# A change to a kernel

A Trainium2 kernel in raw Bass. Each change is traced through the code before it is run; then its result is given, and at the end why.

## The inputs

The reference program's inputs, by name, type and shape:

~~~text
x: float32 [3125, 256]
src: int32 [50000]
dst: int32 [50000]
edge_type_16: int32 [50000]
edge_weight1: float32 [50000, 1]
L0_gnn_w1: float32 [16, 128, 2, 2]
L0_gnn_loop_w1: float32 [256, 256]
L0_gnn_b1: float32 [256]
L0_gnn_w2: float32 [16, 128, 2, 2]
L0_gnn_loop_w2: float32 [256, 256]
L0_gnn_b2: float32 [256]
L0_ffn_Wr: float32 [256, 8]
L0_ffn_br: float32 [8]
L0_ffn_W1: float32 [8, 256, 256]
L0_ffn_b1: float32 [8, 256]
L0_ffn_g1: float32 [8, 256]
L0_ffn_be1: float32 [8, 256]
L0_ffn_m1: float32 [8, 256]
L0_ffn_v1: float32 [8, 256]
L0_ffn_W2: float32 [8, 256, 256]
L0_ffn_b2: float32 [8, 256]
L0_ffn_g2: float32 [8, 256]
L0_ffn_be2: float32 [8, 256]
L0_ffn_m2: float32 [8, 256]
L0_ffn_v2: float32 [8, 256]
L0_ffn_Wo: float32 [8, 256, 256]
L0_ffn_bo: float32 [8, 256]
L1_gnn_W1: float32 [256, 256]
L1_gnn_b1: float32 [256]
L1_gnn_W2: float32 [256, 256]
L1_gnn_att_src: float32 [256]
L1_gnn_att_dst: float32 [256]
L1_gnn_b2: float32 [256]
L1_ffn_Wr: float32 [256, 8]
L1_ffn_br: float32 [8]
L1_ffn_W1: float32 [8, 256, 512]
L1_ffn_b1: float32 [8, 512]
L1_ffn_W2: float32 [8, 512, 256]
L1_ffn_b2: float32 [8, 256]
L1_ffn_gamma: float32 [256]
L1_ffn_beta: float32 [256]
L2_gnn_W_self: float32 [256, 256]
L2_gnn_W_neigh: float32 [256, 256]
L2_ffn_Wg: float32 [256, 8]
L2_ffn_bg: float32 [8]
L2_ffn_W1: float32 [8, 256, 1024]
L2_ffn_b1: float32 [8, 1024]
L2_ffn_W2: float32 [8, 1024, 256]
L2_ffn_b2: float32 [8, 256]
L3_gnn_W1: float32 [256, 256]
L3_gnn_a1_src: float32 [4, 64]
L3_gnn_a1_dst: float32 [4, 64]
L3_gnn_b1: float32 [256]
L3_gnn_ln_g: float32 [256]
L3_gnn_ln_b: float32 [256]
L3_gnn_W2: float32 [256, 256]
L3_gnn_a2_src: float32 [1, 256]
L3_gnn_a2_dst: float32 [1, 256]
L3_gnn_b2: float32 [256]
L3_ffn_attention_mask: float32 [8, 1, 1, 256]
L3_ffn_wr: float32 [256, 1]
L3_ffn_br: float32 [1]
L3_ffn_w1: float32 [256, 1024]
L3_ffn_b1: float32 [1024]
L3_ffn_w2: float32 [1024, 256]
L3_ffn_b2: float32 [256]
~~~

## The kernel

This version passes the check below. Parts that the changes do not touch are left out, as marked.

~~~python
from contextlib import ExitStack
import numpy as np
import concourse.bass as bass
from concourse import mybir
ALU = mybir.AluOpType
ACT = mybir.ActivationFunctionType
AX = mybir.AxisListType.X
F32 = mybir.dt.float32
BF16 = mybir.dt.bfloat16
I32 = mybir.dt.int32
U32 = mybir.dt.uint32
P = 128
D = 256
DC = D // P
N = 3125
NPT = 125
NT = N // NPT
NPAD = NT * P
E = 50000
# ... lines 20 to 29 stand in the diff
BIG = float(2 ** 100)
MAXK = 32
# ... lines 32 to 38 stand in the diff
    def __call__(self, ins):
        ins.then_inc(self.sem, 1)
        self.n += 1
        self.eng.wait_ge(self.sem, self.n)
def hold(eng, sem, count):
    eng.wait_ge(sem, count)
    eng.sem_inc(Net.passed[eng.engine], 1)
def start(eng, *sems):
    for sem in sems:
        eng.sem_inc(sem, 1)
def ahead(eng, sem, count):
    hold(eng, sem, count + 1)
class LoopChain:
    def __init__(self, eng, sem, i, per):
        self.eng, self.sem, self.i, self.per, self.n = eng, sem, i, per, 0
    def __call__(self, ins):
        ins.then_inc(self.sem, 1)
        self.n += 1
        hold(self.eng, self.sem, self.i * self.per + self.n)
    def all(self, steps):
# ... lines 59 to 61 left out
        hold(self.eng, self.sem, self.i * self.per + self.n)
    def end(self):
# ... lines 64 to 73 left out
            def _(sp):
                for sem in self.sems:
                    sp.sem_clear(sem)
    def sb(self, name, shape, dt=F32):
        return self.ctx.enter_context(self.nc.sbuf_tensor(f"{self.tag}_{name}", shape, dt))
    def sem(self, name):
        self.sems.append(self.ctx.enter_context(self.nc.semaphore(f"{self.tag}_{name}")))
        return self.sems[-1]
# ... lines 82 to 87 left out
def floor125(chain, v, q, tmp, qi, x):
    chain(v.tensor_scalar(qi, x, -62.0, 1.0 / NPT, ALU.add, ALU.mult))
    chain(v.tensor_copy(q, qi))
    chain(v.scalar_tensor_tensor(out=tmp, in0=q, scalar=-float(NPT), in1=x, op0=ALU.mult, op1=ALU.add))
    chain(v.scalar_tensor_tensor(out=q, in0=tmp, scalar=float(NPT), in1=q, op0=ALU.is_ge, op1=ALU.add))
    chain(v.tensor_scalar(tmp, tmp, 0.0, -1.0, ALU.is_lt, ALU.mult))
    chain(v.tensor_tensor(q, q, tmp, ALU.add))
def setup(K):
    nc = K.nc
    with Phase(nc, "setup") as ph:
        loaded, iota_done, consts = ph.sem("loaded"), ph.sem("iota_done"), ph.sem("consts")
        zeroed = ph.sem("zeroed")
        irow = ph.sb("irow", [P, P], I32)
        icol = ph.sb("icol", [P, 1], I32)
        block = ph.block()
        @block.gpsimd
        def _(pool):
            pool.iota(irow[:, :], [[1, P]], base=0, channel_multiplier=0).then_inc(iota_done, 1)
            pool.iota(icol[:, :], [[0, 1]], base=0, channel_multiplier=1).then_inc(iota_done, 1)
# ... lines 107 to 112 stand in the diff
            dve.tensor_copy(K.row_b[:, :], irow[:, :]).then_inc(consts, 1)
            dve.memset(K.ones[:, :], 1.0).then_inc(consts, 1)
            dve.wait_ge(consts, 4)
            dve.tensor_scalar(K.ident[:, :], K.row_f[:, :], K.col_f[:, 0:1], None, ALU.is_equal).then_inc(consts, 1)
            dve.tensor_scalar(K.ident_b[:, :], K.row_f[:, :], K.col_f[:, 0:1], None, ALU.is_equal).then_inc(consts, 1)
            dve.tensor_scalar(K.before[:, :], K.row_f[:, :], K.col_f[:, 0:1], None, ALU.is_gt).then_inc(consts, 1)
        @block.sync
        def _(sp):
            x_rows = K.inp["x"].rearrange("(t p) d -> p t d", p=NPT)
            sp.wait_ge(zeroed, 1)
            sp.dma_start(K.x[0:112, :, :], x_rows[0:112]).then_inc(loaded, 16)
            sp.dma_start(K.x[112:NPT, :, :], x_rows[112:NPT]).then_inc(loaded, 16)
            sp.wait_ge(loaded, 32)
def sort_edges(K, rec, addr):
    nc = K.nc
    with Phase(nc, "sort") as ph:
        loaded, filled, defaults = ph.sem("loaded"), ph.sem("filled"), ph.sem("defaults")
        step, sums, iota_done = ph.sem("step"), ph.sem("sums"), ph.sem("iota_done")
# ... lines 131 to 133 left out
        dst, src, bkt, rank, tmp, tmp2, one = (
# ... lines 135 to 138 left out
        tiles, ends, offs = ph.sb("tiles", [P, NT]), ph.sb("ends", [P, NT]), ph.sb("offs", [P, NT])
        tiles_i = ph.sb("tiles_i", [P, NT], I32)
# ... lines 141 to 144 left out
        block = ph.block()
        tail = E - (P - 1) * EC
        ps_tot = K.ps[:, 0, 0:NT]
# ... lines 148 to 162 left out
        def _(pool):
            pool.iota(kt_i[:, :], [[1, KT]], base=0, channel_multiplier=0).then_inc(iota_done, 1)
            pool.iota(ecol_i[:, :], [[1, EC]], base=0, channel_multiplier=0).then_inc(iota_done, 1)
            pool.iota(bnum_i[:, :], [[1, NT]], base=0, channel_multiplier=0).then_inc(iota_done, 1)
        @block.tensor
        def _(pe):
            pe.wait_ge(placed, 1)
            pe.matmul(ps_tot, K.ones[:, :], rowtot[:, 0, :], start=True, stop=True).then_inc(sums, 1)
            pe.matmul(ps_before, K.before[:, :], rowtot[:, 0, :], start=True, stop=True).then_inc(sums, 1)
        @block.vector
        def _(dve):
# ... lines 174 to 194 left out
            link(dve.scalar_tensor_tensor(out=rec[:, :, 0], in0=rec[:, :, 1], scalar=float(R), in1=tmp[:, :],
                                          op0=ALU.mult, op1=ALU.add))
            link(dve.scalar_tensor_tensor(out=rec[:, :, 2], in0=bkt[:, :], scalar=-float(NPT), in1=dst[:, :],
                                          op0=ALU.mult, op1=ALU.add))
            link(dve.tensor_copy(rec[:, :, 3], w[:, :]))
            with dve.Fori(0, NT // UN) as i:
# ... lines 201 to 203 left out
                turn.all([dve.tensor_tensor_scan(scan[:, u, :], one[:, :], mine[:, u, :], 0.0, ALU.mult, ALU.add)
                          for u in range(UN)])
                turn.all([dve.tensor_copy(rowtot[:, 0, bass.ds(i * UN, UN)], scan[:, :, EC - 1])]
                         + [dve.tensor_tensor(mine[:, u, :], mine[:, u, :], scan[:, u, :], ALU.mult) for u in range(UN)])
                for u in range(UN):
                    turn(dve.tensor_tensor(rank[:, :], rank[:, :], mine[:, u, :], ALU.add))
# ... lines 210 to 218 stand in the diff
            link(dve.tensor_tensor(offs[:, :], offs[:, :], ps_before, ALU.add))
            with dve.Fori(0, NT // UN) as i:
                turn = LoopChain(dve, lstep2, i, 2 * UN)
# ... lines 222 to 225 left out
                turn.end()
            link(dve.tensor_copy(ti[:, :], rank[:, :]))
            link(dve.tensor_scalar(ti[:, :], ti[:, :], 7, None, ALU.logical_shift_right))
            link(dve.tensor_copy(tmp[:, :], ti[:, :]))
            link(dve.scalar_tensor_tensor(out=rank[:, :], in0=tmp[:, :], scalar=-float(P), in1=rank[:, :],
                                          op0=ALU.mult, op1=ALU.add))
            link(dve.scalar_tensor_tensor(out=rank[:, :], in0=rank[:, :], scalar=float(KT), in1=tmp[:, :],
                                          op0=ALU.mult, op1=ALU.add))
            link(dve.tensor_scalar(ecol[:, :], ecol[:, :], float(KT * P), None, ALU.add))
            link(dve.scalar_tensor_tensor(out=tmp[:, :], in0=bkt[:, :], scalar=float(NT), in1=ecol[:, :],
# ... lines 236 to 239 left out
            with dve.Fori(0, NT - 1) as b:
                hold(dve, step, link.n + b)
                dve.scalar_tensor_tensor(out=dt[:, :], in0=kt[:, :], scalar=ends[:, bass.ds(b, 1)], in1=dt[:, :],
# ... lines 243 to 248 stand in the diff
        step, turned, copied, stored = (ph.sem(n) for n in ("step", "turned", "copied", "stored"))
        loaded, taken = ph.sem("loaded"), ph.sem("taken")
        s_last, s_last_t, s_last_of, s_counted = (ph.sem(n) for n in ("last", "last_t", "last_of", "counted"))
        rec_sb = ph.sb("rec_sb", [P, KT, 4])
        last = ph.sb("last", [NT, KT], BF16)
        whole, src_p = ph.sb("whole", [P, KT], I32), ph.sb("src_p", [P, KT])
        out = ph.sb("out", [CB, 2, 4, P], BF16)
        block = ph.block()
# ... lines 257 to 286 left out
        def _(pe):
            pe.wait_ge(taken, 4)
            pe.wait_ge(step, 4)
            for i, rows in enumerate((src_p, K.slot_dst)):
                for c in range(4):
                    pe.transpose(K.ps[0:CB, i * 4 + c, 0:P], rows[:, c * CB:(c + 1) * CB], K.ident[:, :]).then_inc(turned, 1)
# ... lines 293 to 302 left out
        def _(sp):
            slots = K.rec_dram[0:KT * P, :].rearrange("(p k) c -> p k c", p=P)
            sp.dma_start(rec_sb[:, :, :], slots).then_inc(loaded, 16)
            sp.wait_ge(copied, 8)
            for i in range(2):
                sp.dma_start(K.pair_rows[i].rearrange("(c k) e -> k c e", k=CB), out[:, i, :, :]).then_inc(stored, 16)
            sp.wait_ge(stored, 32)
# ... lines 310 to 312 left out
def relation_tables(K, tag, w_name, loop_name, pre, pre_steps, norm, scatter=None):
    nc = K.nc
    with Phase(nc, tag) as ph:
        loaded, prep, dchain = ph.sem("loaded"), ph.sem("prep"), ph.sem("dchain")
        s_pre, s_tr, s_xt, s_mm = ph.sem("pre"), ph.sem("tr"), ph.sem("xt"), ph.sem("mm")
# ... lines 318 to 327 left out
        s_var, s_rstd, s_free = ph.sem("var"), ph.sem("rstd"), ph.sem("free")
        if scatter is not None:
            scattered = ph.by_rows("scattered", 2)
        block = ph.block()
# ... lines 332 to 336 left out
        def _(sp):
# ... lines 338 to 344 left out
            with sp.Fori(0, NT // UN) as it:
# ... lines 346 to 352 left out
                sp.sem_inc(s_free, 1)
# ... lines 354 to 399 left out
        def _(act):
            start(act, s_xt, ev_act)
            with act.Fori(0, NT // UN) as it:
# ... lines 403 to 405 left out
                for u in range(UN):
# ... lines 407 to 410 left out
                    act.copy(xt[:, u, :, :], ps_t[u % 2].rearrange("p (c f) -> p c f", c=DC)).then_inc(s_xt, 1)
# ... lines 412 to 421 left out
            def _(pool):
                for j in range(EC):
                    pool.indirect_dma_start(K.rec_dram, bass.IndirectOffsetOnAxis(addr[:, j:j + 1], 0),
                                            rec[:, j, :], None).then_inc(scattered[j % 2], 16)
        @block.tensor
        def _(pe):
# ... lines 428 to 430 left out
            with pe.Fori(0, NT // UN) as it:
                for u in range(UN):
# ... lines 433 to 439 left out
                    for q in range(NQ - 1):
# ... lines 441 to 445 left out
                        pe.matmul(K.ps[:, banks[q % 4], :], xt[:, u, c, :],
                                  diag[:, c, rg * 4:rg * 4 + 4, :].rearrange("p r f -> p (r f)"),
                                  start=True, stop=True).then_inc(s_mm, 1)
                    for c in range(DC):
                        mm = pe.matmul(K.ps[:, 6, 0:D], xt[:, u, c, :], w_loop[:, c, :], start=c == 0, stop=c == DC - 1)
                    mm.then_inc(s_mm, 1)
# ... lines 452 to 492 stand in the diff
            if heads > 1:
                hold(dve, gathered[b], (it + 1) * (16 * G))
            for u in range(G):
                k = g * G + u
                dst = K.slot_dst[:, bass.ds(k, 1)]
                if weights is None or heads > 1:
                    ins = dve.tensor_scalar(hot[:, b, u, :], K.row_f[:, :], dst, None, ALU.is_equal)
                else:
                    w = weights[:, bass.ds(k, 1), 0] if heads else weights[:, bass.ds(k, 1)]
                    ins = dve.tensor_scalar(hot[:, b, u, :], K.row_f[:, :], dst, w, ALU.is_equal, ALU.mult)
                ins.then_inc(s_hot, 1)
                if heads > 1:
                    wide = weights[:, bass.ds(k, 1), :].rearrange("p a h -> p (a h)").unsqueeze(2).to_broadcast([P, heads, W // heads])
                    dve.tensor_tensor(heads_of(msg[:, b, u, :], heads), heads_of(rows_in[:, b, u, :], heads), wide,
# ... lines 507 to 568 stand in the diff
    nc = K.nc
    wide = D * len(w_names) if w_names and not gate_cols else gate_cols
    with Phase(nc, tag) as ph:
        loaded, s_stored = ph.sem("loaded"), ph.sem("stored")
        dchain, bchain, s_var, s_rstd = ph.sem("dchain"), ph.sem("bchain"), ph.sem("var"), ph.sem("rstd")
        s_pre, s_tr, s_xt, s_mm = ph.sem("pre"), ph.sem("tr"), ph.sem("xt"), ph.sem("mm")
# ... lines 575 to 581 left out
        tools.vec, tools.mv, tools.ph, tools.xin = vec, mv, ph, xin
# ... lines 583 to 586 left out
        block = ph.block()
# ... lines 588 to 593 left out
        def _(sp):
# ... lines 595 to 603 left out
            if table is not None:
                rows, ready = table
# ... lines 606 to 660 left out
        def _(act):
            start(act, s_xt, s_apost)
            def front(it):
# ... lines 664 to 666 left out
                for u in range(UN):
# ... lines 668 to 675 left out
                    act.copy(to, ps_t[u % 2].rearrange("p (c f) -> p c f", c=DC)).then_inc(s_xt, 1)
# ... lines 677 to 689 left out
        if copy_xt or keep_xn:
            @block.gpsimd
            def _(pool):
                start(pool, s_kept)
                with pool.Fori(0, NT // UN) as it:
                    for u in range(UN):
                        t = it * UN + u
                        if keep_xn:
                            hold(pool, s_pre, t + 1)
                            pool.tensor_copy(K.aux[:, t, :], xin[:, u, :]).then_inc(s_kept, 1)
# ... lines 700 to 703 left out
        def _(pe):
# ... lines 705 to 707 left out
            with pe.Fori(0, NT // UN) as it:
# ... lines 709 to 715 left out
                for u in range(UN if products else 0):
# ... lines 717 to 726 left out
                    mm.then_inc(s_mm, 1)
# ... lines 728 to 744 left out
def dense_experts(K, tag):
    nc = K.nc
    NE = 8
    CH = UN * P
    HF = CH // 2
    with Phase(nc, tag) as ph:
        consts, prep, turned = ph.sem("consts"), ph.sem("prep"), ph.sem("turned")
        w_in = [ph.sem("w_in0"), ph.sem("w_in1")]
        s_one, s_h1, s_two, s_h2, s_out, s_add = (ph.sem(n) for n in ("one", "h1", "two", "h2", "out", "add"))
# ... lines 754 to 761 left out
        block = ph.block()
# ... lines 763 to 770 left out
        def _(sp):
            for i, n in enumerate(order):
                rows = K.inp[f"L0_ffn_{n}"].rearrange("e (c p) -> (e c) p", p=P)
# ... lines 774 to 884 left out
        tiles = bass.ds(it * UN, UN)
# ... lines 886 to 892 left out
def edge_weights(K, tag, heads, self_tiles):
# ... lines 894 to 896 left out
    GE = 20
    NE = KT // GE
    QB = 4
    BK = GE // QB * H
    SB = 4 if H > 1 else GE
    assert NE % 2 == 0 and SB * NT * H <= 512
    with Phase(nc, tag) as ph:
        step, lchain, split = ph.sem("step"), ph.sem("lchain"), ph.sem("split")
        s_hot, s_away, s_raw, s_sel, s_e, s_top, s_red = (
            ph.sem(n) for n in ("hot", "away", "raw", "sel", "e", "top", "red"))
# ... lines 907 to 911 left out
        rows_in, rows_again = [ph.sem(f"rows_in{b}") for b in range(2)], [ph.sem(f"rows_again{b}") for b in range(2)]
# ... lines 913 to 930 left out
        block = ph.block()
        score_src, score_dst = K.score_src[:, :, 0:H], K.score_dst[:, :, 0:H]
# ... lines 933 to 935 left out
        NM = len(ps_max)
        parts = GE // SB
# ... lines 938 to 975 left out
        link = Chain(nc.vector, step)
# ... lines 977 to 1025 left out
        def _(dve):
# ... lines 1027 to 1048 left out
            def sources(chain, it, k):
                tiles = K.src_tile[:, bass.ds((it * 2 + k) * GE, GE)].unsqueeze(2).to_broadcast([P, GE, NT])
# ... lines 1051 to 1143 left out
        def _(pe):
            pe.sem_inc(s_raw, 2)
            pe.sem_inc(s_top, 2 * BK)
            pe.sem_inc(s_back, 2)
# ... lines 1148 to 1161 left out
            def by_rows(it, k, first, end):
# ... lines 1163 to 1166 left out
                for q in range(first, end):
                    j, h = q // H, q % H
                    bank = ps_max[(q + b * BK) % NM]
                    hold(pe, s_red, g * BK + q + 1)
                    pe.matmul(bank, K.ident_b[:, :], away[:, b, j * QB * P:(j + 1) * QB * P], start=True, stop=False,
                              skip_group_check=True)
# ... lines 1173 to 1206 left out
def finish_attention(K, tag, heads, bias_name, relu=False, to_aux=False):
    nc = K.nc
    f = D // heads
    with Phase(nc, tag) as ph:
        loaded, step = ph.sem("loaded"), ph.sem("step")
        bias, total = ph.sb("bias", [P, D]), ph.sb("total", [P, NT, heads])
        block = ph.block()
        @block.sync
        def _(sp):
            sp.dma_start(bias[:, :], K.inp[bias_name].partition_broadcast(P)).then_inc(loaded, 16)
        @block.vector
# ... lines 1218 to 1227 stand in the diff
                dve.scalar_tensor_tensor(out=K.x[:, :, :], in0=K.aux[:, :, :], scalar=0.0, in1=K.x[:, :, :],
                                         op0=ALU.max, op1=ALU.add)
            elif not to_aux:
                dve.tensor_tensor(K.x[:, :, :], K.x[:, :, :], K.aux[:, :, :], ALU.add)
def add_mean(K, tag):
    nc = K.nc
    with Phase(nc, tag) as ph:
        step = ph.sem("step")
        weight = ph.sb("weight", [P, NT])
        block = ph.block()
        @block.vector
        def _(dve):
            link = Chain(dve, step)
            sums = K.acc[:, :, 0:D]
            link(dve.tensor_scalar(weight[:, :], K.degree[:, :], 1.0, None, ALU.max))
            link(dve.reciprocal(weight[:, :], weight[:, :]))
            link(dve.tensor_tensor(sums, sums, weight[:, :].unsqueeze(2).to_broadcast([P, NT, D]), ALU.mult))
            dve.tensor_tensor(K.x[:, :, :], K.x[:, :, :], sums, ALU.add)
def degree_roots(K):
    with Phase(K.nc, "dinv") as ph:
        a, b = ph.sem("a"), ph.sem("b")
        block = ph.block()
        @block.vector
        def _(dve):
            dve.tensor_scalar(K.dinv[:, :], K.degree[:, :], 1.0, None, ALU.add).then_inc(a, 1)
            dve.wait_ge(b, 1)
            dve.reciprocal(K.dinv[:, :], K.dinv[:, :]).then_inc(a, 1)
        @block.scalar
        def _(act):
            act.wait_ge(a, 1)
            act.sqrt(K.dinv[:, :], K.dinv[:, :]).then_inc(b, 1)
# ... lines 1259 to 1263 left out
        block = ph.block()
        @block.sync
        def _(sp):
            sp.dma_start(bias[:, :], K.inp[bias_name].partition_broadcast(P)).then_inc(loaded, 16)
        @block.vector
        def _(dve):
            link = Chain(dve, step)
            link(dve.tensor_tensor(K.x[:, :, :], K.x[:, :, :], K.acc[:, :, 0:D], ALU.add))
            link(dve.tensor_tensor(K.x[:, :, :], K.x[:, :, :], K.loop_out[:, :, :], ALU.add))
            dve.wait_ge(loaded, 16)
            link(dve.tensor_tensor(K.x[:, :, :], K.x[:, :, :], bias[:, :].unsqueeze(1).to_broadcast([P, NT, D]), ALU.add))
def wide_experts(K, tag, turns, pairs, HC, act, load, target, beside=None):
# ... lines 1276 to 1279 left out
    with Phase(nc, tag) as ph:
        w_in = [ph.sem(f"w_in{b}") for b in range(pairs)]
        s_one, s_h, s_out, s_bias, s_add, s_index = (ph.sem(n) for n in ("one", "h", "out", "bias", "add", "index"))
# ... lines 1283 to 1288 left out
        block = ph.block()
# ... lines 1290 to 1292 left out
        def _(sp):
            with sp.Fori(0, turns) as eo:
                for b in range(pairs):
                    ahead(sp, s_add, eo * (pairs * NT))
                    with nc.allow_non_contiguous_dma(reason="biases by partitions"):
                        load(sp, eo, b, w1[:, b, :, :], w2[:, b, :, :], b1[:, b, :], b2[:, b, :], w_in[b])
# ... lines 1299 to 1337 left out
        def _(pe):
            start(pe, s_out)
            with pe.Fori(0, turns) as eo:
                for b in range(pairs):
                    hold(pe, w_in[b], (eo + 1) * 64)
                    with pe.Fori(0, NCH) as ch:
                        n = ((eo * pairs + b) * NCH + ch) * (HC * 2)
                        m = (eo * pairs + b) * NT + ch * UN
                        for hc in range(HC):
                            for half in range(2):
# ... lines 1348 to 1353 left out
                                mm.then_inc(s_one, 1)
                        hold(pe, s_h, n + HC * 2)
                        for u in range(UN):
# ... lines 1357 to 1360 left out
                            mm.then_inc(s_out, 1)
def route_tokens(K, tag):
    nc = K.nc
    NE = 8
    NS = NB_X * TB
    with Phase(nc, tag) as ph:
        step, counted, zeroed, scan = ph.sem("step"), ph.sem("counted"), ph.sem("zeroed"), ph.sem("scan")
        s_mask, s_slots, s_ring, filled, iota_done = (ph.sem(n) for n in ("mask", "slots", "ring", "filled", "iota_done"))
        moved = ph.by_rows("moved", 1)[0]
        ZC = 8
        zero = ph.sb("zero", [P, NS * D // P // ZC])
        real, pad = ph.sb("real", [P, 1]), ph.sb("pad", [P, 1])
        one = ph.sb("one", [P, NT])
        mask, tot, incl, slot, tmp = (ph.sb(n, [P, NT, NE]) for n in ("mask", "tot", "incl", "slot", "tmp"))
        blocks_i, blocks, ends, first = ph.sb("blocks_i", [P, NE], I32), *(ph.sb(n, [P, NE]) for n in ("blocks", "ends", "first"))
        s12, to = ph.sb("s12", [P, 2, NT]), ph.sb("to", [P, 2, NT])
# ... lines 1377 to 1380 left out
        block = ph.block()
        flat = lambda a: a[:, :, :].rearrange("p t e -> p (t e)")
        ps_before, ps_tot = K.ps[:, 0, 0:NT * NE], K.ps[:, 1, 0:NT * NE]
        @block.sync
        def _(sp):
            sp.wait_ge(filled, 1)
            cells = K.sorted_x[0:NS, :].rearrange("(p r) d -> p (r d)", p=P).rearrange("p (k c) -> p k c", k=ZC)
            for i in range(ZC):
                sp.dma_start(cells[:, i, :], zero[:, :]).then_inc(zeroed, 16)
            sp.wait_ge(zeroed, ZC * 16)
        @block.tensor
        def _(pe):
            pe.wait_ge(s_mask, 1)
            pe.matmul(ps_before, K.before[:, :], flat(mask), start=True, stop=True).then_inc(counted, 1)
            pe.matmul(ps_tot, K.ones[:, :], flat(mask), start=True, stop=True).then_inc(counted, 1)
        @block.vector
        def _(dve):
            link = Chain(dve, step)
            dve.memset(zero[:, :], 0.0).then_inc(filled, 1)
# ... lines 1400 to 1464 left out
def sorted_experts(K, tag, load, act, HC):
    nc = K.nc
    QT = TB // P
    with Phase(nc, tag) as ph:
        w_in = [ph.sem(f"w_in{b}") for b in range(2)]
        s_tr, s_xt, s_one, s_h, s_out, s_y, s_free = (ph.sem(n) for n in ("tr", "xt", "one", "h", "out", "y", "free"))
# ... lines 1471 to 1475 left out
        block = ph.block()
# ... lines 1477 to 1479 left out
        rows = K.sorted_x[0:NB_X * TB, :].rearrange("(n q p) d -> n p q d", q=QT, p=P)
        out_rows = K.sorted_y.rearrange("(n q p) d -> n p q d", q=QT, p=P)
        @block.sync
        def _(sp):
            with sp.Fori(0, NB_X // 2) as it:
                for b in range(2):
                    n = it * 2 + b
                    e = nc.values_load(K.block_expert[0:1, bass.ds(n, 1)], engines=[sp.engine], min_val=0, max_val=7,
                                       skip_runtime_bounds_check_because="it counts 7 comparisons")
                    hold(sp, s_out, (n + 1) * QT)
                    hold(sp, s_y, (n + 1) * QT)
                    with nc.allow_non_contiguous_dma(reason="biases by partitions"):
                        load(sp, e, w1[:, b, :, :], w2[:, b, :, :], b1[:, b, :], b2[:, b, :], w_in[b])
                    sp.dma_start(xs[:, b, :, :], rows[bass.ds(n, 1)].rearrange("a p q d -> p (a q) d")).then_inc(w_in[b], 16)
# ... lines 1494 to 1534 left out
        def _(dve):
            dve.sem_inc(s_y, 2 * QT)
            with dve.Fori(0, NB_X // 2) as it:
                for b in range(2):
                    n = it * 2 + b
                    hold(dve, w_in[b], (it + 1) * 80)
                    hold(dve, s_free, n + 1)
                    for q in range(QT):
                        hold(dve, s_out, n * QT + q + 1 + 2 * QT)
                        dve.tensor_tensor(y[:, b, q, :], ps_out[q], b2[:, b, :], ALU.add).then_inc(s_y, 1)
        @block.gpsimd
        def _(pool):
            pool.sem_inc(s_free, 2)
            with pool.Fori(0, NB_X // 2) as it:
                for b in range(2):
                    n = it * 2 + b
                    hold(pool, s_y, (n + 1) * QT + 2 * QT)
                    pool.dma_start(out_rows[bass.ds(n, 1)].rearrange("a p q d -> p (a q) d"), y[:, b, :, :]).then_inc(stored, 16)
                    hold(pool, stored, (n + 1) * 16)
                    pool.sem_inc(s_free, 1)
def combine_experts(K, tag):
    nc = K.nc
    PARTS = 5
    with Phase(nc, tag) as ph:
        s_ring, s_add, lchain = ph.sem("ring"), ph.sem("add"), ph.sem("lchain")
        gathered = ph.by_rows("gathered", PARTS)
        ring_idx = ph.sb("ring_idx", [P, PARTS, 2], I32)
        rows_in = ph.sb("rows_in", [P, PARTS, 2, D])
        block = ph.block()
        @block.gpsimd
        def _(pool):
            with pool.Fori(0, NT // PARTS) as it:
                for b in range(PARTS):
                    t = it * PARTS + b
                    hold(pool, s_add, t + 1)
                    pool.tensor_copy(ring_idx[:, b, :], K.slots[:, :, t]).then_inc(s_ring, 1)
                    hold(pool, s_ring, t + 1)
                    for i in range(2):
                        pool.indirect_dma_start(rows_in[:, b, i, :], None, K.sorted_y,
                                                bass.IndirectOffsetOnAxis(ring_idx[:, b, i:i + 1], 0)).then_inc(gathered[b], 16)
# ... lines 1575 to 1590 left out
def route_two(K, tag):
    nc = K.nc
    NE, CAP = 8, float(-(-N * 5 // (4 * 8)))
    with Phase(nc, tag) as ph:
        loaded, step, s_logits, s_in, s_exp = (ph.sem(n) for n in ("loaded", "step", "logits", "in", "exp"))
        wr, br = ph.sb("wr", [P, DC, NE]), ph.sb("br", [P, NE])
        total = ph.sb("total", [P, DC])
        p, el, best = ph.sb("p", [P, NE]), ph.sb("el", [P, NE]), ph.sb("best", [P, 8])
        one, pair, index = ph.sb("one", [P, 1]), ph.sb("pair", [P, 2]), ph.sb("index", [P, 8], U32)
        s_total = ph.sem("total")
        block = ph.block()
        @block.sync
        def _(sp):
            sp.dma_start(wr[:, :, :], K.inp["L1_ffn_Wr"].rearrange("(c p) e -> p c e", p=P)).then_inc(loaded, 16)
            sp.dma_start(br[:, :], K.inp["L1_ffn_br"].partition_broadcast(P)).then_inc(loaded, 16)
        @block.tensor
        def _(pe):
            pe.wait_ge(loaded, 32)
            pe.wait_ge(s_total, 1)
            for c in range(DC):
                mm = pe.matmul(K.ps[:, 0, 0:NE], total[:, c:c + 1].to_broadcast([P, P]), wr[:, c, :], start=c == 0, stop=c == DC - 1)
            mm.then_inc(s_logits, 1)
        @block.scalar
        def _(sc):
            for i, a in enumerate((p[:, :], p[:, :], pair[:, 1:2])):
                sc.wait_ge(s_in, i + 1)
                sc.activation(a, a, ACT.Exp).then_inc(s_exp, 1)
# ... lines 1618 to 1646 left out
def add_normed(K, tag, gamma_name, beta_name):
    nc = K.nc
    with Phase(nc, tag) as ph:
# ... lines 1650 to 1652 left out
        block = ph.block()
        @block.sync
        def _(sp):
            sp.dma_start(gamma[:, :], K.inp[gamma_name].partition_broadcast(P)).then_inc(loaded, 16)
            sp.dma_start(beta[:, :], K.inp[beta_name].partition_broadcast(P)).then_inc(loaded, 16)
        @block.scalar
        def _(sc):
            with sc.Fori(0, NT // UN) as it:
                hold(sc, s_var, it + 1)
                sc.sqrt(mv[:, :, 1], mv[:, :, 1]).then_inc(s_rstd, 1)
        @block.vector
        def _(dve):
            dve.wait_ge(loaded, 32)
            with dve.Fori(0, NT // UN) as it:
# ... lines 1667 to 1671 left out
                rows = K.aux[:, bass.ds(it * UN, UN), :]
# ... lines 1673 to 1700 left out
def rank_rows(K, tag):
    nc = K.nc
    with Phase(nc, tag) as ph:
        step, s_row, s_copied, s_diag = (ph.sem(n) for n in ("step", "row", "copied", "diag"))
        diag = ph.sb("diag", [P, NT, NPT])
        block = ph.block()
# ... lines 1707 to 1709 left out
        def _(pe):
            pe.wait_ge(s_diag, 1)
            for i, (a, b) in enumerate(cuts):
                pe.matmul(K.ps[:, i, 0:b - a], K.ones[:, :], flat_diag[:, a:b], start=True, stop=True).then_inc(s_row, 1)
        @block.scalar
        def _(sc):
            for i, (a, b) in enumerate(cuts):
                sc.wait_ge(s_row, i + 1)
                sc.copy(flat[:, a:b], K.ps[:, i, 0:b - a]).then_inc(s_copied, 1)
        @block.vector
        def _(dve):
            link = Chain(dve, step)
            wide = [P, NT, NPT]
            eye = K.ident[:, 0:NPT].unsqueeze(1).to_broadcast(wide)
            dve.tensor_tensor(diag[:, :, :], eye, K.token_w[:, :].unsqueeze(2).to_broadcast(wide), ALU.mult).then_inc(s_diag, 1)
            link(dve.memset(K.earlier[:, 0:N], 1.0))
            link(dve.memset(K.earlier[:, N:2 * N], 0.0))
            link(dve.tensor_scalar(K.earlier[:, N:N + NPT], K.row_f[:, 0:NPT], K.col_f[:, 0:1], None, ALU.is_lt))
            dve.wait_ge(s_copied, len(cuts))
            link(dve.tensor_tensor(diag[:, :, :], flat.rearrange("p (t n) -> p t n", n=NPT), eye, ALU.mult))
            link(dve.tensor_reduce(K.own_value[:, :], diag[:, :, :], AX, ALU.add))
# ... lines 1731 to 1743 left out
        block = ph.block()
        @block.vector
        def _(dve):
            link = Chain(dve, step)
            y = K.acc[:, :, 0:D]
            link(dve.scalar_tensor_tensor(out=gate[:, :], in0=K.rank[:, :], scalar=float(count), in1=K.token_w[:, :],
                                          op0=ALU.is_lt, op1=ALU.mult))
            link(dve.tensor_tensor(y, y, gate[:, :].unsqueeze(2).to_broadcast([P, NT, D]), ALU.mult))
            link(dve.tensor_tensor(K.x[:, :, :], K.x[:, :, :], K.aux[:, :, :], ALU.add))
            dve.tensor_tensor(K.x[:, :, :], K.x[:, :, :], y, ALU.add)
def add_normed(K, tag, gamma_name, beta_name):
    nc = K.nc
    with Phase(nc, tag) as ph:
# ... lines 1757 to 1759 left out
        block = ph.block()
        @block.sync
        def _(sp):
            sp.dma_start(gamma[:, :], K.inp[gamma_name].partition_broadcast(P)).then_inc(loaded, 16)
            sp.dma_start(beta[:, :], K.inp[beta_name].partition_broadcast(P)).then_inc(loaded, 16)
        @block.scalar
        def _(sc):
            with sc.Fori(0, NT // UN) as it:
                hold(sc, s_var, it + 1)
                sc.sqrt(mv[:, :, 1], mv[:, :, 1]).then_inc(s_rstd, 1)
        @block.vector
        def _(dve):
            dve.wait_ge(loaded, 32)
            with dve.Fori(0, NT // UN) as it:
# ... lines 1774 to 1778 left out
                rows = K.aux[:, bass.ds(it * UN, UN), :]
# ... lines 1780 to 1807 left out
def largest_gates(K, tag, count):
    nc = K.nc
    with Phase(nc, tag) as ph:
        step, lchain, s_row, s_copied, s_diag = (ph.sem(n) for n in ("step", "lchain", "row", "copied", "diag"))
        diag, rows = ph.sb("diag", [P, NT, NPT]), ph.sb("rows", [P, NT, NPT])
        earlier = ph.sb("earlier", [P, 2 * N])
        found, value, rank = ph.sb("found", [P, N]), ph.sb("value", [P, NT]), ph.sb("rank", [P, NT])
        block = ph.block()
# ... lines 1816 to 1818 left out
        def _(pe):
            pe.wait_ge(s_diag, 1)
            for i, (a, b) in enumerate(cuts):
                pe.matmul(K.ps[:, i, 0:b - a], K.ones[:, :], flat_diag[:, a:b], start=True, stop=True).then_inc(s_row, 1)
        @block.scalar
        def _(sc):
            for i, (a, b) in enumerate(cuts):
                sc.wait_ge(s_row, i + 1)
                sc.copy(flat[:, a:b], K.ps[:, i, 0:b - a]).then_inc(s_copied, 1)
# ... lines 1828 to 1851 left out
def store(K, out):
    nc = K.nc
    with Phase(nc, "store") as ph:
        stored = ph.sem("stored")
        block = ph.block()
        @block.sync
        def _(sp):
            rows = out.rearrange("(t p) d -> p t d", p=NPT)
            sp.dma_start(rows[0:112], K.x[0:112, :, :]).then_inc(stored, 16)
            sp.dma_start(rows[112:NPT], K.x[112:NPT, :, :]).then_inc(stored, 16)
            sp.wait_ge(stored, 32)
def build(nc, inp, out):
    K = Net()
    K.nc, K.inp = nc, inp
    ctx = ExitStack()
    with ctx:
        def sb(name, shape, dt=F32):
            return ctx.enter_context(nc.sbuf_tensor(name, shape, dt))
        Net.ctx = ctx
        Net.passed = {e.engine: ctx.enter_context(nc.semaphore(f"passed_{name}")) for name, e in (
            ("sp", nc.sync), ("act", nc.scalar), ("pe", nc.tensor), ("dve", nc.vector), ("pool", nc.gpsimd))}
        K.ps = ctx.enter_context(nc.psum_tensor("ps", [P, 8, 512], F32))
        K.x = sb("x_nodes", [P, NT, D])
        K.acc = sb("acc", [P, NT, TW])
        K.loop_out = K.aux = sb("aux", [P, NT, D])
        K.row_f, K.row_b = sb("row_f", [P, P]), sb("row_b", [P, P], BF16)
        K.col_f = sb("col_f", [P, 1])
        K.ident, K.ident_b = sb("ident", [P, P]), sb("ident_b", [P, P], BF16)
        K.before, K.ones = sb("before", [P, P]), sb("ones", [P, P])
# ... lines 1881 to 1886 stand in the diff
        K.att_table = nc.dram_tensor("att_table", [NPAD, TW], F32).ap()
        K.dinv = sb("dinv", [P, NT])
        K.pair_rows = nc.dram_tensor("pair_rows", [2, KT, P], BF16).ap()
# ... lines 1890 to 1893 left out
        def pre_hidden(dve, turn, t, u, xin, mv, bias):
            turn(dve.tensor_tensor(xin, K.acc[:, t, 0:D], bias[:, :], ALU.add))
            turn(dve.tensor_tensor(xin, xin, K.loop_out[:, t, :], ALU.add))
            return dve.tensor_scalar(xin, xin, 0.0, None, ALU.max)
        with ExitStack() as scope:
            rec = scope.enter_context(nc.sbuf_tensor("rec", [P, EC, 4], F32))
            addr = scope.enter_context(nc.sbuf_tensor("addr", [P, EC], I32))
            sort_edges(K, rec, addr)
            relation_tables(K, "rel1", "L0_gnn_w1", "L0_gnn_loop_w1", pre_norm, 2 * UN + 1, True, scatter=(rec, addr))
        K.src_tile, K.tile_f = sb("src_tile", [P, KT]), sb("tile_f", [P, KT])
        K.in_tile = sb("in_tile", [NT, KT], BF16)
        K.last_of = sb("last_of", [CB, 4, NT])
        K.no_edge = sb("no_edge", [P, NT])
# ... lines 1907 to 1911 left out
        K.xt = sb("xt_nodes", [P, DC, NPAD])
        K.gate = sb("gate", [P, NT, 8])
# ... lines 1914 to 1916 left out
        K.edge_w = sb("edge_w", [P, KT, 4])
        K.score_src, K.score_dst = sb("score_src", [P, NT, 4]), sb("score_dst", [P, NT, 4])
# ... lines 1919 to 1925 left out
        node_pass(K, "gcn", ["L1_gnn_W1"], [], normed(K), 0, norm=lambda t: K.x[:, t, :], post=scaled,
                  table=(K.node_table, aux_rows))
        edge_sum(K, "sum3", K.node_table, K.src_row, None)
        def gcn_out(dve, turn, it, xin, tools):
            tiles, wide = bass.ds(it * UN, UN), [P, UN, D]
# ... lines 1931 to 1941 left out
        K.pick = sb("pick", [P, 2], I32)
        node_pass(K, "prep1", [], [], normed(K), 0, norm=lambda t: K.x[:, t, :], keep_xt=True, keep_xn=True)
        route_two(K, "route1")
        def load_picked(sp, eo, b, w1, w2, b1, b2, sem):
            e = nc.values_load(K.pick[0:1, b:b + 1], engines=[sp.engine], min_val=0, max_val=7)
            one = bass.ds(e, 1)
            sp.dma_start(w1, K.inp["L1_ffn_W1"][one, :, :].rearrange("a (c p) n -> p (a c) n", p=P)).then_inc(sem, 16)
            sp.dma_start(w2, K.inp["L1_ffn_W2"][one, :, :].rearrange("a (c p) n -> p (a c) n", p=P)).then_inc(sem, 16)
            sp.dma_start(b1, K.inp["L1_ffn_b1"][one, :].rearrange("a (c p) -> p (a c)", p=P)).then_inc(sem, 16)
            sp.dma_start(b2, K.inp["L1_ffn_b2"][one, :].to_broadcast([P, D])).then_inc(sem, 16)
        wide_experts(K, "ffn1", 1, 2, 4, ACT.Gelu, load_picked, K.aux)
        add_normed(K, "res1b", "L1_ffn_gamma", "L1_ffn_beta")
        def max_k(dve, turn, it, ps, tools):
            tiles = bass.ds(it * UN, UN)
# ... lines 1956 to 1967 left out
        K.slots, K.slot_gate = sb("slots", [P, 2, NT], I32), sb("slot_gate", [P, 2, NT])
        K.block_expert = sb("block_expert", [P, NB_X], I32)
        K.sorted_x = nc.dram_tensor("sorted_x", [NB_X * TB + 2 * NPAD, D], F32).ap()
        K.sorted_y = nc.dram_tensor("sorted_y", [NB_X * TB, D], F32).ap()
        def load_expert(sp, e, w1, w2, b1, b2, sem):
            one = bass.ds(e, 1)
            sp.dma_start(w1, K.inp["L2_ffn_W1"][one, :, :].rearrange("a (c p) n -> p (a c) n", p=P)).then_inc(sem, 16)
            sp.dma_start(w2, K.inp["L2_ffn_W2"][one, :, :].rearrange("a (c p) n -> p (a c) n", p=P)).then_inc(sem, 16)
            sp.dma_start(b1, K.inp["L2_ffn_b1"][one, :].rearrange("a (c p) -> p (a c)", p=P)).then_inc(sem, 16)
            sp.dma_start(b2, K.inp["L2_ffn_b2"][one, :].to_broadcast([P, D])).then_inc(sem, 16)
# ... lines 1978 to 1991 left out
        def mid_norm(dve, turn, it, xin, tools):
            tiles, wide = bass.ds(it * UN, UN), [P, UN, D]
# ... lines 1994 to 1999 left out
        node_pass(K, "gat3", ["L3_gnn_W2"], [(f"L3_gnn_{v}", D) for v in ("ln_g", "ln_b", "a2_src", "a2_dst")],
                  mid_norm, 4, norm=lambda t: K.aux[:, t, :], post=post, post_steps=n, act_post=act_post,
                  table=(K.att_table, acc_rows), ones_cols=ones_of(K, 1))
# ... lines 2003 to 2005 left out
        K.token_w = sb("token_w", [P, NT])
# ... lines 2007 to 2026 left out
def kernel(**inputs):
# ... lines 2028 to 2033 left out
    for name, value in inputs.items():
# ... lines 2035 to 2038 left out
        inp[name] = nc.dram_tensor(f"in_{name}", list(a.shape), _mybir.dt.from_np(a.dtype), kind="ExternalInput").ap()
# ... lines 2040 to 2043 left out
~~~

## The check

Each version is built for the chip and then run in the instruction-level simulator with its race detector on. The run must end, and the outputs must be finite and agree with the reference within bounds. A version can fail by a data race, a semaphore race, a deadlock, NaN or inf, wrong values, a read of memory that it has not written, or a refusal by the build. The simulator fills memory that was never written with NaN and refuses most reads of bytes that still belong to an earlier tile.

## Change 1, to the kernel above

~~~diff
--- before.py
+++ after.py
@@ -20,10 +20,9 @@
 EC = 392
 R = 16
 G = 4
-PAIR = 2
 KT = 440
+KS = 420
 CB = KT // 4
-NG = KT // G
 RING = 5
 UN = 5
 TW = D + 4
@@ -32,7 +31,7 @@
 TB = 256
 NB_X = 32
 LN_EPS = 1e-5
-assert (E + NT * (PAIR * P - 1)) // (PAIR * P) * PAIR <= KT and NG % RING == 0 and NT % UN == 0
+assert (E + NT * (P - 1)) // P <= KS <= KT and KS % (RING * G) == 0 and NT % UN == 0
 class Chain:
     def __init__(self, eng, sem):
         self.eng, self.sem, self.n = eng, sem, 0
@@ -107,6 +106,7 @@
         @block.vector
         def _(dve):
             dve.memset(K.x[:, :, :], 0.0).then_inc(zeroed, 1)
+            dve.memset(K.acc[:, :, D:TW], 0.0)
             dve.wait_ge(iota_done, 2)
             dve.tensor_copy(K.col_f[:, :], icol[:, :]).then_inc(consts, 1)
             dve.tensor_copy(K.row_f[:, :], irow[:, :]).then_inc(consts, 1)
@@ -210,9 +210,9 @@
                 turn.end()
             dve.sem_inc(placed, 1)
             dve.wait_ge(sums, 2)
-            link(dve.tensor_scalar(tiles_i[:, :], ps_tot, float(PAIR * P - 1), None, ALU.add))
-            link(dve.tensor_scalar(tiles_i[:, :], tiles_i[:, :], 8, None, ALU.logical_shift_right))
-            link(dve.tensor_scalar(tiles[:, :], tiles_i[:, :], float(PAIR), None, ALU.mult))
+            link(dve.tensor_scalar(tiles_i[:, :], ps_tot, float(P - 1), None, ALU.add))
+            link(dve.tensor_scalar(tiles_i[:, :], tiles_i[:, :], 7, None, ALU.logical_shift_right))
+            link(dve.tensor_copy(tiles[:, :], tiles_i[:, :]))
             link(dve.tensor_tensor_scan(ends[:, :], one[:, 0:NT], tiles[:, :], 0.0, ALU.mult, ALU.add))
             link(dve.tensor_tensor(offs[:, :], ends[:, :], tiles[:, :], ALU.subtract))
             link(dve.tensor_scalar(offs[:, :], offs[:, :], float(P), -1.0, ALU.mult, ALU.add))
@@ -243,6 +243,8 @@
                                          op0=ALU.is_ge, op1=ALU.add).then_inc(step, 1)
             dve.wait_ge(step, link.n + NT - 1)
             dve.tensor_copy(K.tile_of[:, :], dt[:, :])
+            dve.tensor_copy(K.tile_end[:, 0:NT - 1], ends[:, 0:NT - 1])
+            dve.memset(K.tile_end[:, NT - 1:NT], KS)
 def edge_rows(K):
     nc = K.nc
     with Phase(nc, "edge_rows") as ph:
@@ -452,41 +454,35 @@
 def edge_sum(K, tag, table, rows, weights, count=False, heads=0):
     nc = K.nc
     SLOTS = RING * G
-    GP = G // PAIR
-    BANKS = RING
-    W = heads * (D // heads + 1) if heads else D
+    f = D // heads if heads else D
+    W = heads * (f + 1) if heads else D
     TCOLS = TW if heads else D
     with Phase(nc, tag) as ph:
-        zeroed, s_idx, s_hot, s_mm, s_acc = (ph.sem(n) for n in ("zeroed", "idx", "hot", "mm", "acc"))
-        s_one, s_deg = ph.sem("one"), ph.sem("deg")
+        s_zeroed, s_hot, s_mm, s_free = (ph.sem(n) for n in ("zeroed", "hot", "mm", "free"))
+        s_one, s_out = ph.sem("one"), ph.sem("out")
         gathered = ph.by_rows("gathered", RING)
-        ring_idx = ph.sb("ring_idx", [P, RING, G], I32)
         rows_in = ph.sb("rows_in", [P, RING, G, TCOLS])
         hot = ph.sb("hot", [P, RING, G, P])
         hot_b, one_b = ph.sb("hot_b", [P, RING, G, P], BF16), ph.sb("one_b", [P, 1], BF16)
         msg = ph.sb("msg", [P, RING, G, W]) if heads > 1 else rows_in
+        zero = ph.sb("zero", [P, W])
         block = ph.block()
         per = 2 if count or heads > 1 else 1
-        @block.scalar
-        def _(act):
-            with act.Fori(0, NG // RING) as it:
-                for b in range(RING):
-                    g = it * RING + b
-                    hold(act, s_mm, (g + 1) * G)
-                    act.copy(ring_idx[:, b, :], rows[:, bass.ds(g * G, G)]).then_inc(s_idx, 1)
+        outs = 2 if count or heads else 1
+        def sums(side):
+            return K.ps[:, side, 0:W]
+        def counts(side):
+            return K.ps[:, 2 + side, 0:1]
         @block.gpsimd
         def _(pool):
-            if count:
-                pool.memset(one_b[:, :], 1.0).then_inc(s_one, 1)
-            with pool.Fori(0, NG // RING) as it:
-                for b in range(RING):
-                    g = it * RING + b
-                    hold(pool, s_idx, g + 1)
-                    hold(pool, s_mm, (g + 1) * G)
-                    for u in range(G):
-                        pool.indirect_dma_start(rows_in[:, b, u, :], None, table,
-                                                bass.IndirectOffsetOnAxis(ring_idx[:, b, u:u + 1], 0)
-                                                ).then_inc(gathered[b], 16)
+            for g in range(KS // G):
+                b = g % RING
+                if g >= RING:
+                    pool.wait_ge(s_mm, (g + 1) * G)
+                for u in range(G):
+                    k = g * G + u
+                    pool.indirect_dma_start(rows_in[:, b, u, :], None, table,
+                                            bass.IndirectOffsetOnAxis(rows[:, k:k + 1], 0)).then_inc(gathered[b], 16)
         def one_hot(dve, it, b):
             g = it * RING + b
             hold(dve, s_mm, (g + 1) * G)
@@ -507,62 +503,53 @@
                                       ALU.mult).then_inc(s_hot, 1)
                 if count:
                     dve.tensor_scalar(hot_b[:, b, u, :], K.row_b[:, :], dst, None, ALU.is_equal).then_inc(s_hot, 1)
-        def add(dve, it, b):
-            g = it * RING + b
-            for q in range(GP):
-                n = g * GP + q
-                bank = (b * GP + q) % BANKS
-                tile = nc.values_load(K.tile_of[0:1, bass.ds(g * G + q * PAIR, 1)], engines=[dve.engine], min_val=0,
-                                      max_val=NT - 1, skip_runtime_bounds_check_because="it counts NT - 1 comparisons")
-                hold(dve, s_mm, n * PAIR + PAIR + SLOTS)
-                hold(dve, s_acc, n + BANKS)
-                dve.tensor_tensor(K.acc[:, tile, 0:W], K.acc[:, tile, 0:W], K.ps[:, bank, 0:W], ALU.add).then_inc(s_acc, 1)
+        @block.vector
+        def _(dve):
+            dve.memset(zero[:, :], 0.0).then_inc(s_one, 1)
+            dve.memset(one_b[:, :], 1.0).then_inc(s_one, 1)
+            with dve.Fori(0, KS // SLOTS) as it:
+                for b in range(RING):
+                    one_hot(dve, it, b)
+        @block.scalar
+        def _(act):
+            act.wait_ge(s_one, 2)
+            for side in range(2):
+                act.copy(sums(side), zero[:, :]).then_inc(s_zeroed, 1)
+                act.copy(counts(side), zero[:, 0:1]).then_inc(s_zeroed, 1)
+            for t in range(NT):
+                end = nc.values_load(K.tile_end[0:1, t:t + 1], engines=[act.engine], min_val=0, max_val=KS)
+                hold(act, s_mm, end + SLOTS)
+                if heads:
+                    parts = sums(t % 2).rearrange("p (h f) -> p h f", h=heads)
+                    act.copy(K.aux[:, t, :].rearrange("p (h f) -> p h f", h=heads), parts[:, :, 0:f]).then_inc(s_out, 1)
+                    act.copy(K.score_dst[:, t, 0:heads], parts[:, :, f]).then_inc(s_out, 1)
+                else:
+                    act.copy(K.acc[:, t, 0:D], sums(t % 2)).then_inc(s_out, 1)
                 if count:
-                    hold(dve, s_deg, n + BANKS)
-                    dve.tensor_tensor(K.degree[:, bass.ds(tile, 1)], K.degree[:, bass.ds(tile, 1)],
-                                      K.ps[:, bank, D:D + 1], ALU.add).then_inc(s_deg, 1)
-        @block.vector
-        def _(dve):
-            dve.sem_inc(s_acc, BANKS)
-            dve.sem_inc(s_deg, BANKS)
-            if not heads:
-                dve.memset(K.acc[:, :, :], 0.0).then_inc(zeroed, 1)
+                    act.copy(K.degree[:, t:t + 1], counts(t % 2)).then_inc(s_out, 1)
+                act.wait_ge(s_out, (t + 1) * outs)
                 if count:
-                    dve.memset(K.degree[:, :], 0.0).then_inc(zeroed, 1)
-                dve.wait_ge(zeroed, 2 if count else 1)
-            with dve.Fori(0, NG // RING) as it:
-                ahead = 2 if heads > 1 else RING
-                for b in range(RING + ahead):
-                    if b < RING:
-                        one_hot(dve, it, b)
-                    if b >= ahead:
-                        add(dve, it, b - ahead)
+                    act.copy(counts(t % 2), zero[:, 0:1])
+                act.copy(sums(t % 2), zero[:, :]).then_inc(s_free, 1)
         @block.tensor
         def _(pe):
             pe.sem_inc(s_mm, SLOTS)
-            if count:
-                pe.wait_ge(s_one, 1)
-            with pe.Fori(0, NG // RING) as it:
+            pe.sem_inc(s_free, 2)
+            pe.wait_ge(s_zeroed, 4)
+            with pe.Fori(0, KS // SLOTS) as it:
                 for b in range(RING):
-                    g = it * RING + b
                     hold(pe, gathered[b], (it + 1) * (16 * G))
-                    hold(pe, s_hot, (g + 1) * (G * per))
-                    for q in range(GP):
-                        n = g * GP + q
-                        bank = (b * GP + q) % BANKS
-                        hold(pe, s_acc, n + 1)
+                    for u in range(G):
+                        k = it * SLOTS + b * G + u
+                        tile = nc.values_load(K.tile_of[0:1, bass.ds(k, 1)], engines=[pe.engine], min_val=0, max_val=NT - 1)
+                        side = tile % 2
+                        hold(pe, s_hot, (k + 1) * per)
+                        hold(pe, s_free, tile + 1)
                         if count:
-                            hold(pe, s_deg, n + 1)
-                        for i in range(PAIR):
-                            u = q * PAIR + i
-                            mm = pe.matmul(K.ps[:, bank, 0:W], hot[:, b, u, :], msg[:, b, u, 0:W],
-                                           start=i == 0, stop=i == PAIR - 1)
-                            if not count:
-                                mm.then_inc(s_mm, 1)
-                        for i in range(PAIR if count else 0):
-                            u = q * PAIR + i
-                            pe.matmul(K.ps[:, bank, D:D + 1], hot_b[:, b, u, :], one_b[:, :], start=i == 0,
-                                      stop=i == PAIR - 1, skip_group_check=True).then_inc(s_mm, 1)
+                            pe.matmul(K.ps[:, bass.ds(side + 2, 1), 0:1].rearrange("p a n -> p (a n)"), hot_b[:, b, u, :], one_b[:, :],
+                                      start=False, stop=True, skip_group_check=True)
+                        pe.matmul(K.ps[:, bass.ds(side, 1), 0:W].rearrange("p a n -> p (a n)"), hot[:, b, u, :], msg[:, b, u, 0:W],
+                                  start=False, stop=True, skip_group_check=True).then_inc(s_mm, 1)
 def node_pass(K, tag, w_names, vectors, pre, pre_steps, norm=None, post=None, post_steps=0, act_post=None,
               table=None, keep_xt=False, keep_xn=False, batch_post=None, batch_steps=0, gate_cols=0, gates_exp=True,
               ones_cols=None):
@@ -1218,10 +1205,12 @@
         def _(dve):
             link = Chain(dve, step)
             rows = K.acc[:, :, 0:heads * (f + 1)].rearrange("p t (h f) -> p t h f", h=heads)
-            link(dve.tensor_scalar(total[:, :, :], rows[:, :, :, f], 0.5, None, ALU.max))
+            sums = K.aux[:, :, :].rearrange("p t (h f) -> p t h f", h=heads)
+            link(dve.tensor_tensor(total[:, :, :], rows[:, :, :, f], K.score_dst[:, :, 0:heads], ALU.add))
+            link(dve.tensor_scalar(total[:, :, :], total[:, :, :], 0.5, None, ALU.max))
             link(dve.reciprocal(total[:, :, :], total[:, :, :]))
-            link(dve.tensor_tensor(K.aux[:, :, :].rearrange("p t (h f) -> p t h f", h=heads), rows[:, :, :, 0:f],
-                                   total[:, :, :].unsqueeze(3).to_broadcast([P, NT, heads, f]), ALU.mult))
+            link(dve.tensor_tensor(sums, sums, rows[:, :, :, 0:f], ALU.add))
+            link(dve.tensor_tensor(sums, sums, total[:, :, :].unsqueeze(3).to_broadcast([P, NT, heads, f]), ALU.mult))
             dve.wait_ge(loaded, 16)
             link(dve.tensor_tensor(K.aux[:, :, :], K.aux[:, :, :], bias[:, :].unsqueeze(1).to_broadcast([P, NT, D]), ALU.add))
             if relu:
@@ -1881,6 +1870,7 @@
         K.tile_of, K.rel_row, K.src_row = (sb(n, [P, KT], I32) for n in ("tile_of", "rel_row", "src_row"))
         K.slot_dst, K.slot_w = sb("slot_dst", [P, KT]), sb("slot_w", [P, KT])
         K.degree = sb("degree", [P, NT])
+        K.tile_end = sb("tile_end", [P, NT], I32)
         K.rec_dram = nc.dram_tensor("rec_dram", [KT * P + EC, 4], F32).ap()
         K.rel_table = nc.dram_tensor("rel_table", [NPAD, R, D], F32).ap()
         K.node_table = nc.dram_tensor("node_table", [NPAD, D], F32).ap()
~~~

### Trace

1. The diff, hunk by hunk.
 - Constants: PAIR and NG go, KS = 420 comes, and the assert is rewritten.
 - setup: a DVE memset of `K.acc[:, :, D:TW]`.
 - sort_edges: edges are padded per tile to 128 instead of 256. `K.tile_end` is written.
 - edge_sum: ring_idx, the ACT index copies, the DVE `add` and the zeroing of acc/degree go. Gathers are unrolled on pool. PE accumulates each tile in bank 0/1 (counts in 2/3) with `start=False`. ACT evacuates and re-zeroes. Semaphores: s_zeroed, s_free, s_out, s_one.
 - finish_attention: adds aux + acc and score_dst + acc's denominator.
 - build: `K.tile_end` [P, 25] I32.

2. Constants. (50000 + 25·127)//128 = 53175//128 = 415 ≤ 420 ≤ 440, and 420 % 20 = 0, so the assert holds. KS//SLOTS = 21 trips and KS//G = 105 groups. Whether omitted lines still name PAIR or NG cannot be seen.

3. Sorting. A tile of 2000 edges gives 2127 >> 7 = 16, which is ceil(2000/128). `tiles` is the copy, `ends` the running sum, and `offs` still multiplies by P. `tile_of[k]` counts the 24 `ends` that are ≤ k, so slots from ends[23] to 419 belong to tile 24. `tile_end[24]` is set to KS, which matches that. `ends` was produced under `link` waits before the copy reads it. Spare slots in tile 24 use the default records; their setting is left out, but spare slots existed before too.

4. Gathers. For g = 0..4 there is no wait. At g = 5 `pool.wait_ge(s_mm, (g + 1) * G)` wants 24, that is 20 from `pe.sem_inc(s_mm, SLOTS)` plus 4 matmuls, so group 0 is consumed before slot b = 0 is overwritten. At g = 104 it wants 420, the end of group 99, which is the last user of b = 4. Each `gathered[b]` has four DMAs of 16. PE waits 64·(it+1), and the next group on b is issued only after those matmuls, so no later DMA can fill an earlier count. The index operand `rows[:, k:k + 1]` is an int32 column like `addr[:, j:j + 1]` in the scatter. The removed s_idx wait guarded ring_idx only, which is gone.

5. One-hots. DVE holds s_mm ≥ (g+1)·4 before rewriting hot, hot_b and msg. With count, `per` = 2 and slot k needs 2(k+1) increments. They come in slot order from DVE, both writes of slot k counting. With heads > 1, DVE also waits on `gathered[b]` before reading rows_in; the pool cannot run ahead because s_mm needs s_hot.

6. Does `start=False` from the first matmul accumulate onto stale data? The Trainium skill's PSUM page says such a matmul adds where the written bit is set and overwrites where it is clear, that ScalarE writes change no bits, and that zero is the one seed safe both ways. ACT writes zero into `sums(side)` and `counts(side)` first, and PE does `pe.wait_ge(s_zeroed, 4)`. With the bit clear, the first matmul overwrites and sets it; with the bit set, it adds to zero. Later matmuls add. All cover 128 partitions and the same columns of their bank, so after the first matmul there is no mixed state. No `first_mm` occurs in those banks during the phase.

7. Bank hand-over. Tile 0 needs s_free ≥ 1 and tile 1 needs 2, both met by `pe.sem_inc(s_free, 2)`. Tile 2 shares bank 0 with tile 0 and needs 3, which comes after ACT's re-zero of tile 0. Tile 24 needs 25 = 2 + 23 releases, through tile 22. ACT waits s_mm ≥ end + 20; tile 24 wants 440 = 20 + 420, which is reached. PE may meanwhile write the other side, a different bank, and counts lie in 2/3. There is no cycle: finishing tile t needs only the releases up to t − 2. An empty tile would let ACT copy zeros and release, with the count still in order.

8. Could a count matmul be unfinished when s_mm rises? Its increment is on the following sums matmul; the Trainium skill's TensorE page says matmuls complete in program order. That closes it.

9. ACT's own order. Both reads increment s_out, and `act.wait_ge(s_out, (t + 1) * outs)` precedes the zeroing: count gives acc + degree = 2, heads gives aux + score_dst = 2, plain gives 1. With count, `act.copy(counts(t % 2), zero[:, 0:1])` has no increment, and the next copy raises s_free. Is the count zero covered? The ScalarE queue is strict FIFO and the one-column copy precedes a 256-column copy. The page states FIFO, not completion order in so many words, so a small doubt stays open.

10. one_b and zero. DVE increments s_one twice, ACT waits for 2, and PE waits for ACT's s_zeroed, so PE's read of one_b is ordered through ACT.

11. Operands. W ≤ 260 fp32 is 1040 bytes, within one bank. `parts` is [P, h, f+1]; 0:f goes to aux viewed [P, h, f], and column f to score_dst [P, h]. Shapes agree for 4 heads and for 1 (W = 257). ACT writes fp32 into PSUM, which is legal. Runtime values now steer PE's output bank and the waits, with `tile % 2`; whether the builder lowers that, and how it recycles registers for 25 ACT loads and 20 PE loads, is not shown. values_load without a skip reason already appears in load_picked.

12. Values. Without heads, ACT writes every acc column 0:D and every degree column, so removing the memsets loses nothing there. Columns D:TW get their first zero in setup, behind the phase end. With heads, acc used to be added to, so it holds a prior contribution; finish_attention now adds it to aux and adds the denominators before the 0.5 floor. Every aux tile is written first. Does aux or score_dst hold something still wanted? finish_attention already overwrote all of aux, and score_dst is consumed by edge_weights, whose call order is omitted. Loop output in aux is untouched without heads.

13. Space. ring_idx (80 bytes) goes; zero (at most 1040) and tile_end (100) come. Growth is about 1 KiB and the total cannot be formed.

14. Weighing. No printed line gives a fault. The riskiest access is the accumulation with `start=False` onto ACT's zeros, closed by `hold(pe, s_free, tile + 1)` and s_zeroed. The residual risks are the uncounted count-zero copy and the builder's handling of runtime bank indices. The forecast is that the version should pass.

Verdict before the run: it passes the check (chance of passing: 70 in 100).

### Result

The version passed the check. It also gave the right result on a Trainium2 chip.

## Why change 1 passed

A near version read memory that it had not written, or went out of bounds:

~~~text
RuntimeError: Attempt to read data for sbuf tensor acc (id: 7) accessed memory that's partially uninitialized
~~~

From that version to this one:

~~~diff
--- before.py
+++ after.py
@@ -107,4 +107,5 @@
         def _(dve):
             dve.memset(K.x[:, :, :], 0.0).then_inc(zeroed, 1)
+            dve.memset(K.acc[:, :, D:TW], 0.0)
             dve.wait_ge(iota_done, 2)
             dve.tensor_copy(K.col_f[:, :], icol[:, :]).then_inc(consts, 1)
@@ -517,6 +518,5 @@
                 act.copy(counts(side), zero[:, 0:1]).then_inc(s_zeroed, 1)
             for t in range(NT):
-                end = nc.values_load(K.tile_end[0:1, t:t + 1], engines=[act.engine], min_val=0, max_val=KS,
-                                     skip_runtime_bounds_check_because="it counts at most KS edge tiles")
+                end = nc.values_load(K.tile_end[0:1, t:t + 1], engines=[act.engine], min_val=0, max_val=KS)
                 hold(act, s_mm, end + SLOTS)
                 if heads:
@@ -542,6 +542,5 @@
                     for u in range(G):
                         k = it * SLOTS + b * G + u
-                        tile = nc.values_load(K.tile_of[0:1, bass.ds(k, 1)], engines=[pe.engine], min_val=0, max_val=NT - 1,
-                                              skip_runtime_bounds_check_because="it counts NT - 1 comparisons")
+                        tile = nc.values_load(K.tile_of[0:1, bass.ds(k, 1)], engines=[pe.engine], min_val=0, max_val=NT - 1)
                         side = tile % 2
                         hold(pe, s_hot, (k + 1) * per)
~~~

The old `edge_sum`, with no heads, ran `dve.memset(K.acc[:, :, :], 0.0)` over all 260 columns (`TW = D + 4`, 256 + 4). The new one has ACT write only `K.acc[:, t, 0:D]`, so columns 256 to 259 lost their first writer there. The new line in `setup`, `dve.memset(K.acc[:, :, D:TW], 0.0)`, gives them one.

The near version lacks that line. Its message, "Attempt to read data for sbuf tensor acc (id: 7) accessed memory that's partially uninitialized", names the same buffer, and the memset in `setup` is the line that supplies the missing bytes. The only other difference, the skip reason dropped from two `values_load` calls, writes nothing to `acc`. The message names no reader. Likely it is a later access as wide as `TW`, such as the attention table stored through `acc_rows`; those lines are left out. The deciding rule, that a read of unwritten bytes is refused, is the check's and the message's.

The new accumulation is safe for another reason. The PSUM page says a matmul without `first_mm` adds where the written bit is set and overwrites where it is clear, so a zero seed suits both. ACT writes that zero; `pe.wait_ge(s_zeroed, 4)` and `hold(pe, s_free, tile + 1)` keep PE behind it. The right result on the chip supports this.

The trace in hindsight. The forecast was right. Step 12 decided the nearest risk: "Columns D:TW get their first zero in setup, behind the phase end" names the line that the near version lacks. Step 14 nevertheless ranked the `start=False` accumulation as the riskiest access, and no step asked which later code reads columns 256 to 259.



The pass and the chip run settle, for this build, the doubts of steps 9 and 11 about the count-zero copy without an increment and about PSUM banks chosen at run time. Step 12 rested on left-out lines for the phase end and for the call order of `edge_weights`, step 3 for the default records.

To carry over. When a change replaces a memset of a whole buffer by writes of the columns it computes, list the columns no longer written and find their first writer before any wider later read.
